# Moving the ADC clipping of the convolution outputs off GpSimd: lower bound on ScalarE, upper bound folded into VectorE's group sum

A Trainium2 kernel in raw Bass, reviewed for correctness before it was run.

## The reference

~~~python
import numpy as np
import jax
import jax.numpy as jnp
def _softmax(x, axis=-1):
    return jax.nn.softmax(x, axis=axis)
def _gelu(x):
    return jax.nn.gelu(x, approximate=True)
def _silu(x):
    return jax.nn.silu(x)
def _sigmoid(x):
    return jax.nn.sigmoid(x)
def _layernorm(x, axis=-1, eps=1e-5):
    m = jnp.mean(x, axis=axis, keepdims=True)
    v = jnp.var(x, axis=axis, keepdims=True)
    return (x - m) / jnp.sqrt(v + eps)
def _scatter_add(tgt, idx, src, axis=0):
    return tgt.at[idx].add(src)
def _segment_sum(src, seg, n):
    return jax.ops.segment_sum(src, seg, n)
kernel_name = 'mk_conv_preact_d2_conv_nchw128_1a9ae1'
def setup_inputs(seed: int = 0):
    np.random.seed(seed)
    _w = jnp.asarray
    def _rec_inputs():
        import jax
        import jax.numpy as jnp
        _gk = jax.random.key(seed)
        x = 7.22e-05 + 1 * jax.random.normal(jax.random.fold_in(_gk, 1), (16, 128, 64, 64), jnp.float32)
        return x
    x = _rec_inputs()
    def _L0_conv_setup():
        import jax, jax.numpy as jnp
        import numpy as np
        INPUT_BITS = 8
        OUT_PREC_BITS = 8
        OUT_RANGE_BITS = 4
        VMAX = 0.6
        CUR_SCALE = 0.01
        CUBIC = 0.1
        KH, KW = (3, 3)
        SH, SW = (1, 1)
        PAD = 1
        WP = 4
        B, CIN, COUT, F, T = (16, 128, 128, 64, 64)
        def dac(x):
            levels = 2.0 ** (INPUT_BITS - 1) - 1.0
            return jnp.round(jnp.clip(x, -1.0, 1.0) * levels) / levels * VMAX
        def adc(y):
            step = 2.0 ** (-OUT_PREC_BITS)
            qmax = 2.0 ** OUT_RANGE_BITS
            return jnp.clip(jnp.round(y * CUR_SCALE / step) * step, -qmax, qmax)
        def unfold2d(v, kh, kw, sh, sw):
            _, _, Tin, Fin = v.shape
            Tp = (Tin - kh) // sh + 1
            Fp = (Fin - kw) // sw + 1
            rows = []
            for i in range(kh):
                cols = []
                for j in range(kw):
                    cols.append(v[:, :, i:i + (Tp - 1) * sh + 1:sh, j:j + (Fp - 1) * sw + 1:sw])
                rows.append(jnp.stack(cols, axis=-1))
            return jnp.stack(rows, axis=-2)
        key = jax.random.key(seed)
        k1, k2, k3, k4 = jax.random.split(key, 4)
        return {'x': jax.random.normal(k1, (B, CIN, F, T), dtype=jnp.float32), 'g_pos': jax.random.uniform(k2, (WP - 1, COUT, CIN, KH, KW), dtype=jnp.float32), 'g_neg': jax.random.uniform(k3, (WP - 1, COUT, CIN, KH, KW), dtype=jnp.float32), 'bias': jax.random.normal(k4, (COUT,), dtype=jnp.float32), 'input_factor': jnp.float32(1.0), 'output_factor': jnp.float32(0.05)}
    _L0_conv_all = _L0_conv_setup()
    _L0_conv_in = {k: v for k, v in _L0_conv_all.items() if k in ('g_pos', 'g_neg', 'bias', 'input_factor', 'output_factor', )}
    del _L0_conv_all
    def _L1_conv_setup():
        import jax, jax.numpy as jnp
        import numpy as np
        BS, C, H, W = (4, 128, 64, 64)
        IC = C // 2
        key = jax.random.key(seed)
        k0, k1, k2, k3, k4, k5 = jax.random.split(key, 6)
        s_in = 1.0 / np.sqrt(C)
        s_ic = 1.0 / np.sqrt(IC)
        return {'x': jax.random.normal(k0, (BS, C, H, W), dtype=jnp.float32), 'Wq': jax.random.normal(k1, (IC, C), dtype=jnp.float32) * s_in, 'Wk': jax.random.normal(k2, (IC, C), dtype=jnp.float32) * s_in, 'Wv': jax.random.normal(k3, (IC, C), dtype=jnp.float32) * s_in, 'B': jax.random.normal(k4, (IC, IC), dtype=jnp.float32) * 0.02, 'Wm': jax.random.normal(k5, (C, IC), dtype=jnp.float32) * s_ic}
    _L1_conv_all = _L1_conv_setup()
    _L1_conv_in = {k: v for k, v in _L1_conv_all.items() if k in ('Wq', 'Wk', 'Wv', 'B', 'Wm', )}
    del _L1_conv_all
    return {
        "x": x,
        "L0_conv_g_pos": _L0_conv_in["g_pos"],
        "L0_conv_g_neg": _L0_conv_in["g_neg"],
        "L0_conv_bias": _L0_conv_in["bias"],
        "L0_conv_input_factor": _L0_conv_in["input_factor"],
        "L0_conv_output_factor": _L0_conv_in["output_factor"],
        "L1_conv_Wq": _L1_conv_in["Wq"],
        "L1_conv_Wk": _L1_conv_in["Wk"],
        "L1_conv_Wv": _L1_conv_in["Wv"],
        "L1_conv_B": _L1_conv_in["B"],
        "L1_conv_Wm": _L1_conv_in["Wm"],
    }
def reference(x, L0_conv_g_pos, L0_conv_g_neg, L0_conv_bias, L0_conv_input_factor, L0_conv_output_factor, L1_conv_Wq, L1_conv_Wk, L1_conv_Wv, L1_conv_B, L1_conv_Wm):
    import jax
    import jax.numpy as jnp
    def _L0_conv_ref(x, g_pos, g_neg, bias, input_factor, output_factor):
        import jax, jax.numpy as jnp
        import numpy as np
        INPUT_BITS = 8
        OUT_PREC_BITS = 8
        OUT_RANGE_BITS = 4
        VMAX = 0.6
        CUR_SCALE = 0.01
        CUBIC = 0.1
        KH, KW = (3, 3)
        SH, SW = (1, 1)
        PAD = 1
        WP = 4
        B, CIN, COUT, F, T = (16, 128, 128, 64, 64)
        def dac(x):
            levels = 2.0 ** (INPUT_BITS - 1) - 1.0
            return jnp.round(jnp.clip(x, -1.0, 1.0) * levels) / levels * VMAX
        def adc(y):
            step = 2.0 ** (-OUT_PREC_BITS)
            qmax = 2.0 ** OUT_RANGE_BITS
            return jnp.clip(jnp.round(y * CUR_SCALE / step) * step, -qmax, qmax)
        def unfold2d(v, kh, kw, sh, sw):
            _, _, Tin, Fin = v.shape
            Tp = (Tin - kh) // sh + 1
            Fp = (Fin - kw) // sw + 1
            rows = []
            for i in range(kh):
                cols = []
                for j in range(kw):
                    cols.append(v[:, :, i:i + (Tp - 1) * sh + 1:sh, j:j + (Fp - 1) * sw + 1:sw])
                rows.append(jnp.stack(cols, axis=-1))
            return jnp.stack(rows, axis=-2)
        v = dac(x * input_factor)
        v = jnp.swapaxes(v, -2, -1)
        v = jnp.pad(v, ((0, 0), (0, 0), (PAD, PAD), (PAD, PAD)))
        patches = unfold2d(v, KH, KW, SH, SW)
        fv = patches + CUBIC * patches ** 3
        g = g_pos - g_neg
        outs = [jnp.einsum('bctfyx,ocyx->btfo', fv, g[i]) for i in range(WP - 1)]
        mem_out = adc(outs[-1])
        for i, bit in enumerate(reversed(range(WP - 1))):
            mem_out = mem_out + adc(outs[i]) * 2.0 ** bit
        mem_out = mem_out * output_factor
        result = mem_out + bias
        return jnp.transpose(result, (0, 3, 2, 1))
    def _L1_conv_ref(x, Wq, Wk, Wv, B, Wm):
        import jax, jax.numpy as jnp
        import numpy as np
        BS, C, H, W = (4, 128, 64, 64)
        IC = C // 2
        bs, c, h, w = x.shape
        xf = x.reshape(bs, c, h * w)
        q = jnp.einsum('jc,bct->bjt', Wq, xf)
        k = jnp.einsum('jc,bct->bjt', Wk, xf)
        v = jnp.einsum('jc,bct->bjt', Wv, xf)
        ek = jnp.exp(k)
        eB = jnp.exp(B)
        num = jnp.einsum('ji,bit->bjt', eB, ek * v)
        den = jnp.einsum('ji,bit->bjt', eB, ek)
        out = q * (num / den)
        out = jnp.einsum('oj,bjt->bot', Wm, out)
        return out.reshape(bs, c, h, w)
    def _gn(v, G=32, eps=1e-5):
        B_, C_, H_, W_ = v.shape
        g = v.reshape(B_, G, C_ // G, H_, W_)
        m = jnp.mean(g, axis=(2, 3, 4), keepdims=True)
        s = jnp.var(g, axis=(2, 3, 4), keepdims=True)
        return ((g - m) / jnp.sqrt(s + eps)).reshape(v.shape)
    def _ln_c(v, eps=1e-6):
        m = jnp.mean(v, axis=1, keepdims=True)
        s = jnp.var(v, axis=1, keepdims=True)
        return (v - m) / jnp.sqrt(s + eps)
    def _ln_t(v, eps=1e-5):
        m = jnp.mean(v, axis=-1, keepdims=True)
        s = jnp.var(v, axis=-1, keepdims=True)
        return (v - m) / jnp.sqrt(s + eps)
    def _to_tokens(v):
        B_, C_, H_, W_ = v.shape
        return v.reshape(B_, C_, H_ * W_).transpose(0, 2, 1)
    def _from_tokens(t, like):
        B_, C_, H_, W_ = like.shape
        return t.transpose(0, 2, 1).reshape(B_, C_, H_, W_)
    x = x + _L0_conv_ref(_gn(x), L0_conv_g_pos, L0_conv_g_neg, L0_conv_bias, L0_conv_input_factor, L0_conv_output_factor)
    x = x + _L1_conv_ref(_gn(x), L1_conv_Wq, L1_conv_Wk, L1_conv_Wv, L1_conv_B, L1_conv_Wm)
    return x
_drawn_inputs = setup_inputs
def setup_inputs(seed=0):
    import zlib
    import numpy as np
    out = dict(_drawn_inputs(seed))
    spreads = {}
    factors = {'L0_conv_g_pos': 7.296, 'L0_conv_g_neg': 7.311, 'L1_conv_B': 8.0}
    for name, (base, spread) in spreads.items():
        noise = np.random.default_rng([zlib.crc32(name.encode()), seed]).standard_normal(out[name].shape)
        drawn = base * np.exp(spread * noise) if base else spread * noise
        out[name] = jnp.asarray(drawn.astype(out[name].dtype))
    for name, factor in factors.items():
        out[name] = (out[name] * factor).astype(out[name].dtype)
    return out
~~~

## The kernel before

This version passed the check below.

Parts that the change does not touch are left out, as marked.

~~~python
from contextlib import ExitStack
import concourse.bass as bass
from concourse import mybir
ALU = mybir.AluOpType
ACT = mybir.ActivationFunctionType
F32 = mybir.dt.float32
F16 = mybir.dt.float16
P = 128
B, H, W = 16, 64, 64
NP = 3
IC = 64
GROUP = 4
EPS = 1e-5
ROWS = 16
NG = H // ROWS
PX = ROWS * W
HALF = PX // 2
TP = ROWS // 2
PW = W + 2
STEPS = NG * NP
LAYER2 = 4
LEVELS = 127.0
C = 0.6 / LEVELS
ALPHA = 0.1 * C * C
KAPPA = 1023.0 / (LEVELS + ALPHA * LEVELS ** 3)
WSCALE = 64.0
STEP = 2.0 ** -8
ADC = C * 0.01 / STEP / (KAPPA * WSCALE)
CLIP = 16.0 / STEP
ROUND = 1.5 * 2.0 ** 23
ADC_SCALE = (2 * ADC, ADC, ADC)
ADC_ROUND = (2 * ROUND, ROUND, -ROUND)
ADC_CLIP = (2 * CLIP, CLIP, CLIP)
def conv_layers_kernel(nc, x, g_pos, g_neg, bias, in_factor, out_factor, Wq, Wk, Wv, Bm, Wm, out):
    x_v = x.rearrange("b c h w -> c b (h w)")
    out_v = out.rearrange("b c h w -> c b (h w)")
    gp_v = g_pos.rearrange("i o c y x -> o i (c y x)")
    gn_v = g_neg.rearrange("i o c y x -> o i (c y x)")
    ctx = ExitStack()
    with ctx:
        def sb(name, shape, dt=F32):
            return ctx.enter_context(nc.sbuf_tensor(name, shape, dt))
        def sem(name):
            return ctx.enter_context(nc.semaphore(name))
        xs = [sb(f"xs{i}", [P, H * W]) for i in range(2)]
        x1 = sb("x1", [P, 2, H * W])
        fh = sb("fh", [P, H + 2, PW], F16)
        fl = sb("fl", [P, H + 2, PW], F16)
        T = [sb(f"T{i}", [P, 2, 4, H // 2, PW], F16) for i in range(2)]
        TH = [t[:, 0] for t in T]
        TL = [t[:, 1] for t in T]
        WH = sb("WH", [P, NP, 3, 4, P], F16)
        WL = sb("WL", [P, NP, 3, 4, P], F16)
        lv = [sb(f"lv{i}", [P, PX]) for i in range(2)]
        nn = sb("nn", [P, PX], F16)
        m2 = sb("m2", [P, HALF])
        u = [sb(f"u{i}", [P, ROWS, W]) for i in range(NP)]
        zf = sb("zf", [P, HALF])
        last_t = T[0][:, :, :, :, :].rearrange("p a b c d -> p (a b c d)")
# ... lines 60 to 103 left out
        CK = P * 9
        gp = x1[:, 0, 0:NP * CK]
        gn = x1[:, 1, 0:NP * CK]
        ws = T[1][:, :, :, :, :].rearrange("p a b c d -> p (a b c d)")[:, 0:2 * 9 * 2 * P].bitcast(F32)
        ws = ws.rearrange("p (i y j c) -> p i y j c", i=NP, y=3, j=2)
        wqk_in, wv_in, bm_in, wm_in = (x1[:, 1, NP * CK + n * P:NP * CK + (n + 1) * P] for n in range(4))
        esum = ek[0][:, 0:3 * P].rearrange("p (y c) -> p y c", y=3)
        pairs = [ctx.enter_context(nc.psum_tensor(f"pair{i}", [P, 2, HALF], F32)) for i in range(3)]
        L = [ctx.enter_context(nc.psum_tensor(f"L{i}", [P, HALF], F32)) for i in range(2)]
        banks = [[t[:, :] for t in L]] + [[t[:, 0, :], t[:, 1, :]] for t in pairs]
        loaded = [sem(f"loaded{g}") for g in range(NG)]
        stored = [sem(f"stored{g}") for g in range(NG)]
        g_loaded = [sem(f"g_loaded{i}") for i in range(NP)]
        small_loaded = sem("small_loaded")
        factors_loaded = sem("factors_loaded")
        pads_zero = sem("pads_zero")
        consts_made = sem("consts_made")
        const_step = sem("const_step")
        w_diff = sem("w_diff")
        w_step = sem("w_step")
        w_turned = sem("w_turned")
        w_high = sem("w_high")
        w_done = sem("w_done")
        zeroed = sem("zeroed")
        b_exp = sem("b_exp")
        small_turned = sem("small_turned")
        small_high = sem("small_high")
        small_done = sem("small_done")
        mid_ready = sem("mid_ready")
        m2_copied = sem("m2_copied")
        mid_mixed = sem("mid_mixed")
        conv_ready = sem("conv_ready")
        rounded = sem("rounded")
        clipped01 = sem("clipped01")
        clipped = sem("clipped")
        summed = sem("summed")
        combined = sem("combined")
        biased = sem("biased")
        first_done = sem("first_done")
        leveled = sem("leveled")
        clip_lo = sem("clip_lo")
        quantised = sem("quantised")
        squared = sem("squared")
        cubed = sem("cubed")
        f_ready = sem("f_ready")
        fh_ready = sem("fh_ready")
        fl_ready = sem("fl_ready")
        th_ready = sem("th_ready")
        tl_ready = sem("tl_ready")
        stats_in = [sem("stats_in0"), sem("stats_in1")]
        aggregated = [sem("aggregated0"), sem("aggregated1")]
        spread = [sem("spread0"), sem("spread1")]
# ... lines 156 to 176 left out
        o_high = sem("o_high")
        o_low = sem("o_low")
        mix_ready = sem("mix_ready")
        second_done = sem("second_done")
        def waits_apart(eng, *waits):
            values = [v if isinstance(v, int) else eng.to_reg(v) for _, v in waits]
            eng.wait_ge(consts_made, 1)
            for (s, _), v in zip(waits, values):
                eng.wait_ge(s, v)
        def turn_bank(n):
            return pairs[n // 2][:, n % 2, :] if n < 6 else L[n % 2][:, :]
        def winograd_rows(eng, f, t, g):
            d = [f[:, g * ROWS + k:g * ROWS + k + ROWS - 1:2, :] for k in range(4)]
            rows = slice(g * TP, (g + 1) * TP)
            eng.tensor_tensor(t[:, 0, rows, :], d[0], d[2], ALU.subtract)
            eng.tensor_tensor(t[:, 1, rows, :], d[1], d[2], ALU.add)
            eng.tensor_tensor(t[:, 2, rows, :], d[2], d[1], ALU.subtract)
            return eng.tensor_tensor(t[:, 3, rows, :], d[3], d[1], ALU.subtract)
        def clip_plane(eng, n):
            i = n % NP
            return eng.tensor_scalar(u[i][:, :, :], u[i][:, :, :], ADC_ROUND[i] + ADC_CLIP[i],
                                     ADC_ROUND[i] - ADC_CLIP[i], ALU.min, ALU.max)
        block = ctx.enter_context(nc.Block())
        def nth(image, per_image, m, back=0):
            return image * per_image + (m + 1 - back * per_image)
        def phases(eng, phase):
            phase(0, 0, (False, False, True, True))
            phase(1, 1, (False, True, True, True))
            with eng.Fori(2, B - 3, 2) as p:
                phase(p, 0, (True, True, True, True))
                phase(p + 1, 1, (True, True, True, True))
            phase(B - 2, 0, (True, True, True, True))
            phase(B - 1, 1, (True, True, True, False))
            phase(B, 0, (True, True, False, False))
        @block.sync
        def _(sp):
            def load(image, parity, g):
                cols = slice(g * PX, (g + 1) * PX)
                sp.dma_start(xs[parity][:, cols].rearrange("p (a n) -> p a n", a=1),
                             x_v[:, bass.ds(image, 1), cols]).then_inc(loaded[g], 16)
# ... lines 217 to 224 left out
            sp.dma_start(inf[:, :], in_factor.partition_broadcast(P)).then_inc(factors_loaded, 16)
            sp.dma_start(bcol[:, :], bias.rearrange("(c a) -> c a", a=1)).then_inc(factors_loaded, 16)
            sp.dma_start(outf[:, :], out_factor.partition_broadcast(P)).then_inc(factors_loaded, 16)
            for i in range(NP):
                sp.dma_start(gp[:, i * CK:(i + 1) * CK], gp_v[:, i, :]).then_inc(g_loaded[i], 16)
                sp.dma_start(gn[:, i * CK:(i + 1) * CK], gn_v[:, i, :]).then_inc(g_loaded[i], 16)
# ... lines 231 to 259 left out
        def _(pe):
# ... lines 261 to 290 left out
            def middle(p, parity, n, j, first_image):
                g, i = divmod(n, NP)
                if j == 1:
# ... lines 294 to 298 left out
                    else:
                        pe.wait_ge(rounded, nth(p, STEPS, n - 3))
                last = taps(pairs[n % 3][:, j - 1, :], i, parity, g, j, True)
                if j == 2:
                    last.then_inc(mid_ready, 1)
            def outer(p, parity, n, j):
                g, i = divmod(n, NP)
                if j == 0:
                    pe.wait_ge(mid_mixed, nth(p, STEPS, n))
                last = taps(pairs[n % 3][:, j // 3, :], i, parity, g, j, False)
                if j == 3:
# ... lines 310 to 322 left out
            def keys_values(image, k, w, nxt):
# ... lines 324 to 334 left out
                if w:
                    pe.wait_ge(rounded, STEPS * B)
                project(banks[w][0], 1, w)
                project(banks[w][1], 2, w).then_inc(kv_ready, 1)
# ... lines 339 to 397 left out
        def _(act):
            def high_weights(i):
                for y in range(3):
                    n = 3 * i + y
                    act.wait_ge(w_turned, n + 1)
                    nc.scalar.activation(WH[:, i, y, :, :].rearrange("p j o -> p (j o)"), turn_bank(n),
                                         ACT.Identity, scale=WSCALE).then_inc(w_high, 1)
            def small_weights():
                act.wait_ge(small_turned, 1)
                nc.scalar.activation(wqkv[0][:, :], L[0][:, 0:3 * IC], ACT.Identity, scale=WSCALE)
                nc.scalar.activation(wmh[:, :], L[1][:, P:2 * P], ACT.Identity, scale=WSCALE).then_inc(small_high, 1)
                act.wait_ge(zeroed, 2)
                for h in range(2):
                    d = slice(h * IC, (h + 1) * IC)
                    nc.scalar.activation(eb2[d, d], L[1][d, d], ACT.Exp).then_inc(b_exp, 1)
            def level(image, parity, q):
                if q == 0:
                    act.wait_ge(scale_ready, nth(image, 1, 0))
                b = q % 2
                if not (isinstance(image, int) and image == 0 and q < 2):
                    act.wait_ge(fl_ready, nth(image, NG, q - 2))
                    act.wait_ge(fh_ready, nth(image, NG, q - 2))
                nc.scalar.activation(lv[b][:, :], xs[parity][:, q * PX:(q + 1) * PX], ACT.Identity,
                                     bias=bi1[:, :], scale=sc1[:, :]).then_inc(leveled, 1)
            def cubic(image, q):
                b = q % 2
                act.wait_ge(quantised, nth(image, NG, q))
                nc.scalar.activation(lv[b][:, :], nn[:, :], ACT.Square).then_inc(squared, 1)
                act.wait_ge(squared, nth(image, NG, q))
                nc.scalar.activation(lv[b][:, :], lv[b][:, :], ACT.Identity, bias=KAPPA,
                                     scale=KAPPA * ALPHA).then_inc(cubed, 1)
            def copy_m2(p, n, first_image):
                act.wait_ge(mid_ready, nth(p, STEPS, n))
                if not first_image or n >= 1:
                    act.wait_ge(mid_mixed, nth(p, STEPS, n - 1))
                nc.scalar.copy(m2[:, :], pairs[n % 3][:, 1, :]).then_inc(m2_copied, 1)
            def adc_round(p, n, first_image):
                i = n % NP
                act.wait_ge(conv_ready, nth(p, STEPS, n))
                if not first_image or n >= NP:
                    act.wait_ge(first_done, nth(p, NG, n // NP - 1))
                nc.scalar.activation(u[i][:, :, :].rearrange("p (t e) w -> p e t w", e=2),
                                     pairs[n % 3][:, :, :].rearrange("p e (t w) -> p e t w", w=W),
                                     ACT.Identity, bias=ADC_ROUND[i],
                                     scale=ADC_SCALE[i]).then_inc(rounded, 1)
            def add_bias(p, parity, g):
                xg = xs[parity][:, g * PX:(g + 1) * PX]
                nc.scalar.activation(xg, xg, ACT.Identity, bias=bcol[:, :]).then_inc(biased, 1)
            def z_high(image, parity, k, w):
                if k == 0:
                    act.wait_ge(z_scale, nth(image, 1, 0))
                if not w:
                    act.wait_ge(q_ready, nth(image, NG, k - 1))
                nc.scalar.activation(zh[w], x1[:, parity, k * PX:(k + 1) * PX], ACT.Identity,
                                     bias=bi2[:, :], scale=rs[1][:, :]).then_inc(zh_ready, 1)
            def exponent(image, k, w):
                act.wait_ge(kv_ready, nth(image, NG, k))
                nc.scalar.activation(ek[w], banks[w][0], ACT.Exp, scale=1.0 / WSCALE).then_inc(exp_ready, 1)
            def gated_high(image, k, w):
                act.wait_ge(o_ready, nth(image, NG, k))
                nc.scalar.copy(sa[w][0:IC, :], rec[w][0:IC, :])
                nc.scalar.copy(sbb[w][IC:P, :], rec[w][IC:P, :]).then_inc(o_high, 1)
            def phase(p, parity, images):
                prev2, prev, cur, nxt = images
                first_image = isinstance(p, int) and p == 0
                for n in range(STEPS):
                    k, late = divmod(n - LAYER2, 2)
                    second = prev and cur and n >= LAYER2
                    if cur:
                        copy_m2(p, n, first_image)
                    if first_image and n == 0:
                        high_weights(NP - 1)
                    if first_image and n == 1:
                        small_weights()
                    if second:
                        gated_high(p - 1, k, 0) if late else exponent(p - 1, k, 0)
                    if cur and n % NP == 2:
                        add_bias(p, parity, n // NP)
                    if prev and cur and n in (3, 5, 7, 9):
# ... lines 477 to 485 left out
                if not cur and prev:
                    for k in range(NG):
                        z_high(p - 1, 1 - parity, k, k)
                    for stage in (exponent, gated_high):
                        for k in range(NG):
                            stage(p - 1, k, k)
            act.wait_ge(consts_made, 1)
            level(0, 0, 0)
            level(0, 0, 1)
# ... lines 495 to 503 left out
        def _(dve):
            def sum_weights(i):
                dve.wait_ge(w_diff, i + 1)
                d = gp[:, i * CK:(i + 1) * CK].rearrange("p (c y x) -> p y x c", y=3, x=3)
                nc.vector.tensor_tensor(esum, d[:, :, 0, :], d[:, :, 2, :], ALU.add).then_inc(w_step, 1)
                dve.wait_ge(w_step, 4 * i + 1)
                nc.vector.tensor_scalar(esum, esum, 0.5, None, ALU.mult).then_inc(w_step, 1)
                dve.wait_ge(w_step, 4 * i + 2)
                for j in range(2):
                    nc.vector.scalar_tensor_tensor(out=ws[:, i, :, j, :], in0=d[:, :, 1, :], scalar=0.5 - j, in1=esum,
                                                   op0=ALU.mult, op1=ALU.add).then_inc(w_step, 1)
                dve.wait_ge(w_step, 4 * i + 4)
            def low_weights(i):
                for y in range(3):
                    n = 3 * i + y
                    dve.wait_ge(w_high, n + 1)
                    nc.vector.scalar_tensor_tensor(out=WL[:, i, y, :, :].rearrange("p j o -> p (j o)"),
                                                   in0=turn_bank(n), scalar=WSCALE,
                                                   in1=WH[:, i, y, :, :].rearrange("p j o -> p (j o)"),
                                                   op0=ALU.mult, op1=ALU.subtract).then_inc(w_done, 1)
            def small_low():
                dve.wait_ge(b_exp, 2)
# ... lines 526 to 535 left out
            def channel_stats(which, src, image, g):
# ... lines 537 to 541 left out
                if g == NG - 1:
                    waits_apart(dve, (stats_in[which], nth(image, NG, NG - 1)))
                    nc.vector.bn_aggr(mv[which][:, :], st[:, :, :].rearrange("p a b -> p (a b)")
                                      ).then_inc(aggregated[which], 1)
            def group_moments(which, image):
                dve.wait_ge(grouped[which], nth(image, 1, 0))
                nc.vector.bn_stats(gst[which][:, :], L[which][:, 0:GROUP]).then_inc(gstats[which], 1)
                waits_apart(dve, (gstats[which], nth(image, 1, 0)))
                nc.vector.bn_aggr(gmv[which][:, :], gst[which][:, :]).then_inc(gmean[which], 1)
                dve.wait_ge(gmean[which], nth(image, 1, 0))
                nc.vector.tensor_scalar(gv[which][:, :], L[which][:, GROUP:GROUP + 1], 1.0 / GROUP, gmv[which][:, 1:2],
                                        ALU.mult, ALU.add).then_inc(gvar[which], 1)
            def stats_x(image, parity, g):
                dve.wait_ge(loaded[g], nth(image, 16, 15))
                channel_stats(0, xs[parity], image, g)
            def quantise(image, q):
                b = q % 2
                dve.wait_ge(leveled, nth(image, NG, q))
                nc.vector.tensor_scalar(lv[b][:, :], lv[b][:, :], ROUND, ROUND - LEVELS, ALU.add, ALU.max
                                        ).then_inc(clip_lo, 1)
                dve.wait_ge(clip_lo, nth(image, NG, q))
                nc.vector.tensor_scalar(nn[:, :], lv[b][:, :], ROUND + LEVELS, ROUND, ALU.min, ALU.subtract
                                        ).then_inc(quantised, 1)
            def split_f(image, q):
                b = q % 2
                dve.wait_ge(cubed, nth(image, NG, q))
                nc.vector.tensor_tensor(lv[b][:, :], lv[b][:, :], nn[:, :], ALU.mult).then_inc(f_ready, 1)
                dve.wait_ge(f_ready, nth(image, NG, q))
                if q == 0 and not (isinstance(image, int) and image == 0):
                    dve.wait_ge(th_ready, nth(image, NG, NG - 1, 1))
                    dve.wait_ge(fl_ready, nth(image, NG, NG - 1, 1))
                rows = slice(1 + q * ROWS, 1 + (q + 1) * ROWS)
                nc.vector.tensor_scalar(fh[:, rows, 1:1 + W], lv[b][:, :].rearrange("p (r w) -> p r w", w=W),
                                        ROUND, ROUND, ALU.add, ALU.subtract).then_inc(fh_ready, 1)
            def rows_high(image, parity, g):
                dve.wait_ge(fh_ready, nth(image, NG, min(g + 1, NG - 1)))
                if not (isinstance(image, int) and image < 2):
                    dve.wait_ge(conv_ready, nth(image, STEPS, STEPS - 1, 2))
                winograd_rows(nc.vector, fh, TH[parity], g).then_inc(th_ready, 1)
            def mix_middle(p, n):
                pair, m = pairs[n % 3], m2
                dve.wait_ge(m2_copied, nth(p, STEPS, n))
                nc.vector.tensor_tensor(pair[:, 1, :], pair[:, 0, :], m[:, :], ALU.subtract)
                nc.vector.tensor_tensor(pair[:, 0, :], pair[:, 0, :], m[:, :], ALU.add).then_inc(mid_mixed, 1)
            def clip(p, n):
                dve.wait_ge(rounded, nth(p, STEPS, n))
                clip_plane(nc.vector, n).then_inc(clipped, 1)
            def finish_group(p, parity, g):
                uu = [t[:, :, :].rearrange("p r w -> p (r w)") for t in u]
                cols = slice(g * PX, (g + 1) * PX)
                dve.wait_ge(clipped, nth(p, NG, g))
                dve.wait_ge(clipped01, nth(p, 2 * NG, 2 * g + 1))
                nc.vector.tensor_tensor(uu[1], uu[1], uu[2], ALU.add).then_inc(summed, 1)
                dve.wait_ge(summed, nth(p, NG, g))
                nc.vector.scalar_tensor_tensor(out=uu[1], in0=uu[0], scalar=ADC_ROUND[0], in1=uu[1],
                                               op0=ALU.subtract, op1=ALU.add).then_inc(combined, 1)
                dve.wait_ge(combined, nth(p, NG, g))
                dve.wait_ge(biased, nth(p, NG, g))
                if g == 0 and not (isinstance(p, int) and p < 2):
                    for k in range(NG):
                        dve.wait_ge(stored[k], nth(p, 16, 15, 2))
                nc.vector.scalar_tensor_tensor(out=x1[:, parity, cols], in0=uu[1], scalar=fin[:, :],
                                               in1=xs[parity][:, cols], op0=ALU.mult, op1=ALU.add
                                               ).then_inc(first_done, 1)
            def stats_x1(p, parity, g):
                dve.wait_ge(first_done, nth(p, NG, g))
                channel_stats(1, x1[:, parity, :], p, g)
            def weighted_values(image, k, w):
                dve.wait_ge(exp_ready, nth(image, NG, k))
                nc.vector.scalar_tensor_tensor(out=ekv[w], in0=banks[w][1], scalar=1.0 / WSCALE, in1=ek[w],
                                               op0=ALU.mult, op1=ALU.mult).then_inc(ekv_ready, 1)
            def ratio(image, k, w):
                dve.wait_ge(nd_ready, nth(image, NG, k))
                nc.vector.reciprocal(rec[w], banks[w][0]).then_inc(rec_ready, 1)
# ... lines 616 to 622 left out
            def gated_low(image, k, w):
                dve.wait_ge(o_high, nth(image, NG, k))
                nc.vector.tensor_tensor(sa[w][IC:P, :], rec[w][0:IC, :], sa[w][0:IC, :], ALU.subtract)
                nc.vector.tensor_tensor(sbb[w][0:IC, :], rec[w][IC:P, :], sbb[w][IC:P, :], ALU.subtract
                                        ).then_inc(o_low, 1)
            def second_residual(image, parity, k, w):
                dve.wait_ge(mix_ready, nth(image, NG, k))
                for h in range(2):
                    xh = x1[:, parity, (2 * k + h) * HALF:(2 * k + h + 1) * HALF]
                    last = nc.vector.scalar_tensor_tensor(out=xh, in0=banks[w][1 - h], scalar=1.0 / WSCALE,
                                                          in1=xh, op0=ALU.mult, op1=ALU.add)
                last.then_inc(second_done, 1)
            def last_z_low(image, parity, k):
                dve.wait_ge(z_scale, nth(image, 1, 0))
                nc.vector.tensor_scalar(lv[k // 2][:, :], x1[:, parity, k * PX:(k + 1) * PX], rs[1][:, :], bi2[:, :],
                                        ALU.mult, ALU.add).then_inc(last_zf, 1)
                dve.wait_ge(last_zf, k // 2 + 1)
                dve.wait_ge(zh_ready, nth(image, NG, k))
                nc.vector.tensor_tensor(zl[k], lv[k // 2][:, :], zh[k], ALU.subtract).then_inc(last_zl, 1)
            def phase(p, parity, images):
                prev2, prev, cur, nxt = images
                p_is_first = isinstance(p, int) and p == 0
                for n in range(STEPS):
                    k, late = divmod(n - LAYER2, 2)
                    second = prev and cur and n >= LAYER2
                    m, image, mpar = (n - 2, p, parity) if n >= 2 else (n - 2 + STEPS, p - 1, 1 - parity)
                    have = cur if n >= 2 else prev
                    whole = have and m % NP == NP - 1
                    if prev2 and n == 0:
                        second_residual(p - 2, parity, NG - 1, 0)
                    if second and not late and k:
                        second_residual(p - 1, 1 - parity, k - 1, 0)
                    if cur:
                        mix_middle(p, n)
                    if second:
                        gate(p - 1, k, 0) if late else weighted_values(p - 1, k, 0)
                    if whole:
                        clip(image, m)
                    if second and late:
                        gated_low(p - 1, k, 0)
                    if whole:
                        finish_group(image, mpar, m // NP)
                    if second and not late:
                        ratio(p - 1, k, 0)
                    if whole:
                        stats_x1(image, mpar, m // NP)
                    if nxt and n < NG - 1:
                        stats_x(p + 1, 1 - parity, n)
                    if nxt and n == 2:
                        stats_x(p + 1, 1 - parity, NG - 1)
                    if prev and n == 2:
                        group_moments(1, p - 1)
                    if nxt and n == 3:
                        group_moments(0, p + 1)
                    if p_is_first and n == 0:
                        low_weights(NP - 1)
                    if p_is_first and n == 1:
                        small_low()
# ... lines 681 to 715 left out
            nc.vector.tensor_reduce(mask[:, :], ident[:, :].rearrange("p (b j) -> p j b", j=GROUP),
                                    mybir.AxisListType.X, ALU.add).then_inc(mask_made, 1)
            for g in range(NG):
                stats_x(0, 0, g)
# ... lines 720 to 735 left out
        def _(pool):
            c = const_step
            nc.gpsimd.memset(ident[:, :], 0.0).then_inc(c, 1)
            pool.wait_ge(c, 1)
            nc.gpsimd.affine_select(out=ident[:, :], in_=ident[:, :], compare_op=ALU.not_equal, fill=1.0,
                                    base=0, pattern=[[-1, P]], channel_multiplier=1).then_inc(c, 1)
            nc.gpsimd.memset(mhalf[:, :], -0.5)
            nc.gpsimd.memset(gsum[:, :], 1.0).then_inc(c, 1)
            gs = gsum[:, :].rearrange("p (b j) -> p b j", j=GROUP)
            pool.wait_ge(c, 3)
            nc.gpsimd.affine_select(out=gs, in_=gs, compare_op=ALU.is_ge, fill=0.0, base=0,
                                    pattern=[[-GROUP, P // GROUP], [0, GROUP]], channel_multiplier=1).then_inc(c, 1)
            pool.wait_ge(c, 4)
            nc.gpsimd.affine_select(out=gs, in_=gs, compare_op=ALU.is_ge, fill=0.0, base=GROUP - 1,
                                    pattern=[[GROUP, P // GROUP], [0, GROUP]], channel_multiplier=-1).then_inc(c, 1)
            pool.wait_ge(c, 5)
            pool.wait_ge(mask_made, 1)
            pool.wait_ge(factors_loaded, 16 * 3)
            nc.gpsimd.tensor_scalar(inf[:, :], inf[:, :], LEVELS, None, ALU.mult).then_inc(consts_made, 1)
            pool.wait_ge(consts_made, 1)
            def weight_difference(i):
                pool.wait_ge(g_loaded[i], 32)
                gi = gp[:, i * CK:(i + 1) * CK]
                nc.gpsimd.tensor_tensor(gi, gi, gn[:, i * CK:(i + 1) * CK], ALU.subtract).then_inc(w_diff, 1)
            def spread_stats(which, image):
                waits_apart(pool, (aggregated[which], nth(image, 1, 0)))
                nc.gpsimd.tensor_scalar(gin[which][:, 0:GROUP], mask[:, :], mv[which][:, 0:1], None, ALU.mult)
                nc.gpsimd.tensor_copy(gin[which][:, GROUP:GROUP + 1], mv[which][:, 1:2]).then_inc(spread[which], 1)
            def inverse_std(which, image):
                s = pool_step[which]
                waits_apart(pool, (gvar[which], nth(image, 1, 0)))
                nc.gpsimd.tensor_scalar(rs[which][:, :], gv[which][:, :], EPS, None, ALU.add).then_inc(s, 1)
                pool.wait_ge(s, nth(image, 2, 0))
                nc.gpsimd.tensor_tensor(rs[which][:, :], rs[which][:, :], mhalf[:, :], ALU.pow).then_inc(s, 1)
            def scale_x(image):
                inverse_std(0, image)
                pool.wait_ge(pool_step[0], nth(image, 2, 1))
                if not (isinstance(image, int) and image == 0):
                    pool.wait_ge(leveled, nth(image, NG, NG - 1, 1))
                nc.gpsimd.tensor_tensor(sc1[:, :], rs[0][:, :], inf[:, :], ALU.mult).then_inc(scale_made, 1)
                waits_apart(pool, (scale_made, nth(image, 1, 0)))
                nc.gpsimd.tensor_scalar(bi1[:, :], gmv[0][:, 0:1], sc1[:, :], -1.0, ALU.mult, ALU.mult
                                        ).then_inc(scale_ready, 1)
            def scale_z(image):
                inverse_std(1, image)
                waits_apart(pool, (pool_step[1], nth(image, 2, 1)))
                nc.gpsimd.tensor_scalar(bi2[:, :], gmv[1][:, 0:1], rs[1][:, :], -1.0, ALU.mult, ALU.mult
                                        ).then_inc(z_scale, 1)
            def z_low(image, parity, k, w):
                for h in range(2):
                    c = 2 * k + h
                    done = c if w == 0 else 2 * (k // 2) + h
                    if done == 0:
                        waits_apart(pool, (z_scale, nth(image, 1, 0)))
                    else:
                        waits_apart(pool, (zl_ready, nth(image, 2 * NG, done - 1)))
                    nc.gpsimd.tensor_scalar(zf[:, :], x1[:, parity, c * HALF:(c + 1) * HALF], rs[1][:, :],
                                            bi2[:, :], ALU.mult, ALU.add).then_inc(zf_ready, 1)
                    pool.wait_ge(zf_ready, nth(image, 2 * NG, done))
                    pool.wait_ge(zh_ready, nth(image, NG, k))
                    cols = slice(h * HALF, (h + 1) * HALF)
                    nc.gpsimd.tensor_tensor(zl[w][:, cols], zf[:, :], zh[w][:, cols], ALU.subtract
                                            ).then_inc(zl_ready, 1)
            def low_part(image, q):
                pool.wait_ge(fh_ready, nth(image, NG, q))
                rows = slice(1 + q * ROWS, 1 + (q + 1) * ROWS)
                if q == 0 and not (isinstance(image, int) and image == 0):
                    pool.wait_ge(tl_ready, nth(image, NG, NG - 1, 1))
                nc.gpsimd.tensor_tensor(fl[:, rows, 1:1 + W], lv[q % 2][:, :].rearrange("p (r w) -> p r w", w=W),
                                        fh[:, rows, 1:1 + W], ALU.subtract).then_inc(fl_ready, 1)
            def rows_low(image, parity, g):
                pool.wait_ge(fl_ready, nth(image, NG, min(g + 1, NG - 1)))
                if not (isinstance(image, int) and image < 2):
                    pool.wait_ge(conv_ready, nth(image, STEPS, STEPS - 1, 2))
                winograd_rows(nc.gpsimd, fl, TL[parity], g).then_inc(tl_ready, 1)
            def phase(p, parity, images):
                prev2, prev, cur, nxt = images
                second = prev and cur
                def clip(image, n):
                    waits_apart(pool, (rounded, nth(image, STEPS, n)))
                    clip_plane(nc.gpsimd, n).then_inc(clipped01, 1)
                if prev:
                    clip(p - 1, STEPS - 2)
                if cur:
                    low_part(p, 3)
                if prev:
                    spread_stats(1, p - 1)
                if cur:
                    rows_low(p, parity, 2)
                    clip(p, 0)
                if nxt:
                    spread_stats(0, p + 1)
                if prev:
                    scale_z(p - 1)
                if second:
                    z_low(p - 1, 1 - parity, 0, 0)
                if cur:
                    clip(p, 1)
                if nxt:
                    scale_x(p + 1)
                if cur:
                    rows_low(p, parity, 3)
                if second:
                    z_low(p - 1, 1 - parity, 1, 0)
                if cur:
                    clip(p, 3)
                if nxt:
                    low_part(p + 1, 0)
                if cur:
                    clip(p, 4)
                if second:
                    z_low(p - 1, 1 - parity, 2, 0)
                if nxt:
                    low_part(p + 1, 1)
                if cur:
                    clip(p, 6)
                if second:
                    z_low(p - 1, 1 - parity, 3, 0)
                if cur:
                    clip(p, 7)
                if nxt:
                    rows_low(p + 1, 1 - parity, 0)
                    low_part(p + 1, 2)
                if cur:
                    clip(p, 9)
                if nxt:
                    rows_low(p + 1, 1 - parity, 1)
                if not cur:
                    for k in (1, 3):
                        z_low(p - 1, 1 - parity, k, k)
            spread_stats(0, 0)
            scale_x(0)
            weight_difference(0)
            weight_difference(1)
            pool.wait_ge(pads_zero, 2)
            low_part(0, 0)
            weight_difference(2)
            low_part(0, 1)
            rows_low(0, 0, 0)
            low_part(0, 2)
            rows_low(0, 0, 1)
            phases(pool, phase)
_INS = ["x", "L0_conv_g_pos", "L0_conv_g_neg", "L0_conv_bias", "L0_conv_input_factor", "L0_conv_output_factor",
        "L1_conv_Wq", "L1_conv_Wk", "L1_conv_Wv", "L1_conv_B", "L1_conv_Wm"]
_OUT = ((B, P, H, W), "float32")
def kernel(**inputs):
# ... lines 882 to 887 left out
    for name in _INS:
        a = _np.atleast_1d(_np.ascontiguousarray(inputs[name]))
        arrays[f"in_{name}_dram"] = a
        args.append(nc.dram_tensor(f"in_{name}_dram", a.shape, _mybir.dt.from_np(a.dtype), kind="ExternalInput").ap())
    shape, dtype = _OUT
    args.append(nc.dram_tensor("out_0_dram", shape, _mybir.dt.from_np(_np.dtype(dtype)), kind="ExternalOutput").ap())
# ... lines 894 to 897 left out
~~~

## The change

The first layer rounds three conductance planes to ADC codes, clips them and sums them. Previously GpSimd clipped planes 0 and 1 and VectorE clipped plane 2. Now ScalarE, right after rounding a plane, removes the rounding constant and applies the lower bound with one Relu, leaving `code + clip`. VectorE applies the upper bounds of planes 0 and 1 with `min` inside the instructions that already add the planes, and that of plane 2 in a `tensor_scalar` that also takes away the three offsets once. In its `phase`, GpSimd then has only the group-norm constants and the low halves of the operands left to do.

~~~diff
--- before.py
+++ after.py
@@ -28,9 +28,9 @@
 ADC = C * 0.01 / STEP / (KAPPA * WSCALE)
 CLIP = 16.0 / STEP
 ROUND = 1.5 * 2.0 ** 23
 ADC_SCALE = (2 * ADC, ADC, ADC)
-ADC_ROUND = (2 * ROUND, ROUND, -ROUND)
+ADC_ROUND = (2 * ROUND, ROUND, ROUND)
 ADC_CLIP = (2 * CLIP, CLIP, CLIP)
 def conv_layers_kernel(nc, x, g_pos, g_neg, bias, in_factor, out_factor, Wq, Wk, Wv, Bm, Wm, out):
     x_v = x.rearrange("b c h w -> c b (h w)")
     out_v = out.rearrange("b c h w -> c b (h w)")
@@ -133,9 +133,9 @@
         m2_copied = sem("m2_copied")
         mid_mixed = sem("mid_mixed")
         conv_ready = sem("conv_ready")
         rounded = sem("rounded")
-        clipped01 = sem("clipped01")
+        clipped_low = sem("clipped_low")
         clipped = sem("clipped")
         summed = sem("summed")
         combined = sem("combined")
         biased = sem("biased")
@@ -191,12 +191,8 @@
             eng.tensor_tensor(t[:, 0, rows, :], d[0], d[2], ALU.subtract)
             eng.tensor_tensor(t[:, 1, rows, :], d[1], d[2], ALU.add)
             eng.tensor_tensor(t[:, 2, rows, :], d[2], d[1], ALU.subtract)
             return eng.tensor_tensor(t[:, 3, rows, :], d[3], d[1], ALU.subtract)
-        def clip_plane(eng, n):
-            i = n % NP
-            return eng.tensor_scalar(u[i][:, :, :], u[i][:, :, :], ADC_ROUND[i] + ADC_CLIP[i],
-                                     ADC_ROUND[i] - ADC_CLIP[i], ALU.min, ALU.max)
         block = ctx.enter_context(nc.Block())
         def nth(image, per_image, m, back=0):
             return image * per_image + (m + 1 - back * per_image)
         def phases(eng, phase):
@@ -439,8 +435,11 @@
                 nc.scalar.activation(u[i][:, :, :].rearrange("p (t e) w -> p e t w", e=2),
                                      pairs[n % 3][:, :, :].rearrange("p e (t w) -> p e t w", w=W),
                                      ACT.Identity, bias=ADC_ROUND[i],
                                      scale=ADC_SCALE[i]).then_inc(rounded, 1)
+                act.wait_ge(rounded, nth(p, STEPS, n))
+                nc.scalar.activation(u[i][:, :, :], u[i][:, :, :], ACT.Relu,
+                                     bias=ADC_CLIP[i] - ADC_ROUND[i]).then_inc(clipped_low, 1)
             def add_bias(p, parity, g):
                 xg = xs[parity][:, g * PX:(g + 1) * PX]
                 nc.scalar.activation(xg, xg, ACT.Identity, bias=bcol[:, :]).then_inc(biased, 1)
             def z_high(image, parity, k, w):
@@ -582,20 +581,20 @@
                 pair, m = pairs[n % 3], m2
                 dve.wait_ge(m2_copied, nth(p, STEPS, n))
                 nc.vector.tensor_tensor(pair[:, 1, :], pair[:, 0, :], m[:, :], ALU.subtract)
                 nc.vector.tensor_tensor(pair[:, 0, :], pair[:, 0, :], m[:, :], ALU.add).then_inc(mid_mixed, 1)
-            def clip(p, n):
-                dve.wait_ge(rounded, nth(p, STEPS, n))
-                clip_plane(nc.vector, n).then_inc(clipped, 1)
             def finish_group(p, parity, g):
                 uu = [t[:, :, :].rearrange("p r w -> p (r w)") for t in u]
                 cols = slice(g * PX, (g + 1) * PX)
+                dve.wait_ge(clipped_low, nth(p, STEPS, NP * g + 2))
+                nc.vector.tensor_scalar(uu[2], uu[2], 2 * ADC_CLIP[2], sum(ADC_CLIP), ALU.min, ALU.subtract
+                                        ).then_inc(clipped, 1)
                 dve.wait_ge(clipped, nth(p, NG, g))
-                dve.wait_ge(clipped01, nth(p, 2 * NG, 2 * g + 1))
-                nc.vector.tensor_tensor(uu[1], uu[1], uu[2], ALU.add).then_inc(summed, 1)
+                nc.vector.scalar_tensor_tensor(out=uu[1], in0=uu[1], scalar=2 * ADC_CLIP[1], in1=uu[2],
+                                               op0=ALU.min, op1=ALU.add).then_inc(summed, 1)
                 dve.wait_ge(summed, nth(p, NG, g))
-                nc.vector.scalar_tensor_tensor(out=uu[1], in0=uu[0], scalar=ADC_ROUND[0], in1=uu[1],
-                                               op0=ALU.subtract, op1=ALU.add).then_inc(combined, 1)
+                nc.vector.scalar_tensor_tensor(out=uu[1], in0=uu[0], scalar=2 * ADC_CLIP[0], in1=uu[1],
+                                               op0=ALU.min, op1=ALU.add).then_inc(combined, 1)
                 dve.wait_ge(combined, nth(p, NG, g))
                 dve.wait_ge(biased, nth(p, NG, g))
                 if g == 0 and not (isinstance(p, int) and p < 2):
                     for k in range(NG):
@@ -655,10 +654,8 @@
                     if cur:
                         mix_middle(p, n)
                     if second:
                         gate(p - 1, k, 0) if late else weighted_values(p - 1, k, 0)
-                    if whole:
-                        clip(image, m)
                     if second and late:
                         gated_low(p - 1, k, 0)
                     if whole:
                         finish_group(image, mpar, m // NP)
@@ -810,55 +807,37 @@
                 winograd_rows(nc.gpsimd, fl, TL[parity], g).then_inc(tl_ready, 1)
             def phase(p, parity, images):
                 prev2, prev, cur, nxt = images
                 second = prev and cur
-                def clip(image, n):
-                    waits_apart(pool, (rounded, nth(image, STEPS, n)))
-                    clip_plane(nc.gpsimd, n).then_inc(clipped01, 1)
-                if prev:
-                    clip(p - 1, STEPS - 2)
                 if cur:
                     low_part(p, 3)
                 if prev:
                     spread_stats(1, p - 1)
                 if cur:
                     rows_low(p, parity, 2)
-                    clip(p, 0)
                 if nxt:
                     spread_stats(0, p + 1)
                 if prev:
                     scale_z(p - 1)
                 if second:
                     z_low(p - 1, 1 - parity, 0, 0)
-                if cur:
-                    clip(p, 1)
                 if nxt:
                     scale_x(p + 1)
                 if cur:
                     rows_low(p, parity, 3)
                 if second:
                     z_low(p - 1, 1 - parity, 1, 0)
-                if cur:
-                    clip(p, 3)
                 if nxt:
                     low_part(p + 1, 0)
-                if cur:
-                    clip(p, 4)
                 if second:
                     z_low(p - 1, 1 - parity, 2, 0)
                 if nxt:
                     low_part(p + 1, 1)
-                if cur:
-                    clip(p, 6)
                 if second:
                     z_low(p - 1, 1 - parity, 3, 0)
-                if cur:
-                    clip(p, 7)
                 if nxt:
                     rows_low(p + 1, 1 - parity, 0)
                     low_part(p + 1, 2)
-                if cur:
-                    clip(p, 9)
                 if nxt:
                     rows_low(p + 1, 1 - parity, 1)
                 if not cur:
                     for k in (1, 3):
~~~

## The check

The check is the build for the chip, then a run in the instruction-level simulator with its race detector on. The run must end, and the outputs must be finite and agree with the reference within bounds. The ways it can end:

A. it passes
B. a data race: two accesses to the same memory (SBUF, PSUM or DRAM) that nothing orders, a PSUM bank conflict among them
C. a semaphore race: a wait that different increments can meet, or an increment or clear that is not ordered with a wait and can change what the wait sees
D. deadlock or hang: instructions wait on each other for ever, whether the build finds the cycle, the simulator stops, or the run times out
E. NaN or inf turns up in an output or on the way
F. wrong values: finite, but they differ from the reference by more than the check allows
G. a read of memory that was never written or still holds another tile's data, or an access out of bounds
H. the build refuses the kernel: no space, an operand or instruction that the hardware rules do not allow, or a check of the builder such as low-precision accumulation
I. the chip stops the program with an error

## The review, before the run

**Numerics.** `CLIP` is 4096 and `ROUND` is 12582912.
- The Relu biases are -12578816 (planes 1 and 2) and -25157632 (plane 0). The first is below 2^24 and the second is even and below 2^25, so both are exact in fp32.
- Subtracting them from a rounded `u` is exact. The Relu gives max(code + clip, 0).
- Plane 2 becomes min(u2, 8192) - 16384. Plane 1 adds min(u1, 8192) and plane 0 adds min(u0, 16384).
- The offsets 8192 + 4096 + 4096 equal `sum(ADC_CLIP)` = 16384, so the result is the old sum of clipped codes. `fin` needs no change.
- Plane 2 now rounds around +ROUND instead of -ROUND. Half-to-even is symmetric, so the codes are the same.

**u[i], ScalarE.** The rounding activation increments `rounded`. The in-place Relu follows `act.wait_ge(rounded, nth(p, STEPS, n))`, the same self-wait idiom as `squared` in `cubic`. Safe.

**u[i], ScalarE to VectorE.** `clipped_low` gets 12 increments per image from one engine. `finish_group` waits for `nth(p, STEPS, NP * g + 2)` = 12p + 3g + 3, so all three planes of group g are clipped. The largest value is 192.

**u[i], reuse.** The next group's rounding waits for `first_done` of the previous group. That increment follows every VectorE read of the three planes. Safe.

**Inside finish_group.** `clipped` is incremented once per group and waited at 4p + g + 1. `summed` and `combined` keep their counts. Each in-place result is waited for before it is read.

**PSUM pairs.** PE reuses a pair after `rounded`. Only the first activation reads PSUM, so that meaning is unchanged.

**Orderings that GpSimd's clips used to supply.** GpSimd may now run ahead, so each of its writes needs its own wait:
- `TL`: `rows_low` waits for `conv_ready` of image - 2.
- `fl`: `low_part` waits for `tl_ready` of the previous image.
- `sc1`, `bi1`: `scale_x` waits for `leveled` of the previous image.
- `rs[1]`, `bi2`: the preceding `z_low` waited for `zh_ready` of the last block, so ScalarE's reads are over.
- `zl[0]`: written after `zh_ready` of block k, which follows `q_ready` of block k - 1.
- `gin`: `aggregated` comes after VectorE's earlier wait on `grouped`.

**Orderings that VectorE got from `clipped01`.**
- `fh`: `split_f` waits for `fl_ready` of the previous image.
- `mv`: protected by VectorE's wait on `grouped`.
- `gv` and `gmv`: protected through `scale_ready` or `z_scale`, then ScalarE, then back to VectorE.
- `x1`: protected by `stored` and `mix_ready`.
- `lv`: ScalarE's `level` waits for `fl_ready` and `fh_ready`.

None of these depended on a clip.

**Startup aliases.** `ws` takes the first 4608 of 16896 fp16 elements of `T[1]`, while `TL[1]` starts at 8448. `rows_low(1, ...)` is also downstream of VectorE's waits on the weight work. Safe.

**Deadlock.** VectorE used to wait for `rounded` of the same plane at the same step. `clipped_low` follows on ScalarE with only a self-wait between. GpSimd only loses waits, so no new cycle appears.

**Operands.** `min` in `tensor_scalar` and `scalar_tensor_tensor` on VectorE is ordinary, and the SBUF inputs start at the same partition. The Trainium skill's "ScalarE: Activation LUTs" puts relu among the cheap functions present in every table set, so it sits beside Exp, Identity and Square.

**Least trust.** `ACT.Relu` with a float `bias=ADC_CLIP[i] - ADC_ROUND[i]`. Identity with arbitrary float biases (`KAPPA`, `ADC_ROUND[i]`) was already accepted. The other functions in the shown code only use the default bias. The same Trainium skill page describes immediate scale and bias as a property of ACTIVATE itself, so acceptance is likely, but no line shown proves it for Relu. A use of the removed names in the elided lines is a smaller doubt.

Chances: A 79%, B 5%, C 2%, D 2%, E 1%, F 3%, G 1%, H 6%, I 1%.

Forecast: A.

## The result

The version passed the check.

## Which parts matter

Each of these was run through the same check:

- the change without its part at lines 195 to 443 (from `def clip_plane(eng, n):`) of the kernel before: deadlocked ("DeadlockException: Deadlock detected! / simulate(): machine quiescent with 44 timeline(s) still parked — deadlock: /   core 0 I-4086: parked on SemWait { wait: SyncWait { sync_type: semaphore, id: 137, ant_name: Some("first_done"), wait_mode: sem_ge_imm, wait_value: Some(1), wait_reg: None }, receive_overhead_ns: 8 }")

## Why

**What the change must keep.** The old kernel clipped each plane with one `tensor_scalar` whose bounds included the rounding constant. The new kernel splits the clip in two. ScalarE applies the lower bound with `ACT.Relu`, and VectorE applies the upper bound with `ALU.min` inside the sum.

**Numbers.** With `CLIP` = 4096 and `ROUND` = 12582912, the Relu biases are -12578816 for planes 1 and 2 and -25157632 for plane 0. The first is below 2^24. The second is even and below 2^25. Both are exact in fp32.

After the Relu each plane holds code + clip, floored at 0. The three `min` bounds are 16384, 8192 and 8192. The three offsets, 8192 + 4096 + 4096 = 16384, come off once through `sum(ADC_CLIP)`. That is why `ADC_ROUND[2]` no longer needs its minus sign, though the bias `ADC_CLIP[2] - ADC_ROUND[2]` would have removed a negative constant too: every plane now sheds its own rounding constant in the Relu, where before planes 1 and 2 cancelled theirs in the sum. Omitting the `sum(ADC_CLIP)` subtraction would leave 16384 codes in every result before `fin`. Not run.

**ScalarE on itself.** The Relu reads `u[i]` just after the rounding activation wrote it, behind `act.wait_ge(rounded, nth(p, STEPS, n))`. The Trainium skill, in "VectorE: DVE Perf Modes", reports stale reads between neighbouring dependent instructions of one engine with no semaphore. Leaving that wait out would be the small slip here. Not run.

**ScalarE to VectorE.** `clipped_low` rises 12 times per image. `finish_group` waits for 12p + 3g + 3, which is exactly the third plane of group g. One less would let VectorE read plane 2 before its Relu. Not run.

The part run decides whether this hand-off carries weight. Without lines 195 to 443 the increments of `clipped_low` are gone while the wait in `finish_group` stays. In code order, ScalarE's `adc_round` for n = 0, 1, 2 of image 0 needs no `first_done`; for n = 3 it waits for `first_done` at `nth(0, 4, 0)` = 1. VectorE's first `finish_group` waits for `clipped_low` at 3, and only at its end increments `first_done`. So VectorE waits for increments that no instruction makes, and `adc_round` at n = 3 would wait for VectorE. The printed message, parked on `first_done` with `wait_value: Some(1)`, fits this. It is starvation, not a circle among the engines.

**Reuse of `u`.** `adc_round` waits for `first_done` of the previous group, whose increment is carried by the last of the four VectorE instructions that read `u`, each behind a wait on the one before. The Relu adds no increment to `rounded`, so PE's waits on `rounded` keep their meaning. Had it shared that semaphore, those counts would have doubled. Not run.

**GpSimd running ahead.** Dropping its clips drops its waits on `rounded`. Its writes keep their own: `rows_low` waits for `conv_ready` of two images back (12p for image p + 1), `low_part` for `tl_ready`, and `scale_x` for `leveled`. The full version passed with the race detector on.

**What is not settled.** The message names neither the engine of I-4086 nor the other 43 parked timelines. No run removes any single wait, so which of the remaining orderings are essential rests on reading. The part left out also covers the deletion of `clip_plane`, but the new code does not call that helper, so the missing increments are the reason that fits.

## On a chip

A simulator pass does not show that the chip's Relu returns max(`x + bias`, 0) exactly for these large biases. The Trainium skill's "ScalarE activation tables" says that a segment which is itself a cubic is evaluated with only the Horner roundings, and this makes exactness likely. Nothing shown ran this kernel on a chip.

## The review in hindsight

The forecast was right. The deciding step was the count for `clipped_low`: "12 increments per image from one engine" against a wait of "12p + 3g + 3", with the reuse of `u` closed by `first_done`. The part run bears on exactly this hand-off: with the increments taken away, the kernel stalls, and the printed wait on `first_done` at 1 is the one expected from `adc_round` at n = 3.

The exact arithmetic of the biases and of the 16384 offset was also worked out, which left little wrong-values risk on paper. Listing what GpSimd's lost waits had ordered was the proper test for a race, since a removed wait can be someone else's guard.

The place given least trust, a float bias on `ACT.Relu`, was accepted by the build. Holding 6% for a refusal was reasonable, because no shown line used Relu that way.

The deadlock argument has two halves: "GpSimd only loses waits, so no new cycle appears" covers GpSimd alone. The VectorE half rests on the preceding sentence, that the Relu follows the rounding directly on ScalarE with only a self-wait between. That step is sound.

## What to carry to other kernels

When work moves from one engine to another, match the new semaphore's increments to its waits and make sure both halves arrive together: in the part run here the wait without its producer stalled the machine, and the message can name a semaphore further down the chain than the one that is starved. When an engine loses waits, list every buffer it reads or writes and find the wait that still guards each. When a clip is split into a shifted Relu and a later `min`, check that each bias is exact in fp32 and that the offsets are removed exactly once.
